# A change to a kernel

A Trainium2 kernel in Tile for eight cores. Each change is traced through the code before it is run; then its result is given, and at the end why.

## The inputs

From the reference program:

~~~python
kernel_name = 'mk_recurrent_d1_jaxref_r4_9cc255'
~~~

The reference program's inputs, by name, type and shape, before any split over the cores:

~~~text
L0_attn_u: bfloat16 [8, 1024, 256]
L0_attn_D: bfloat16 [256]
L0_attn_Lambda_re: bfloat16 [64]
L0_attn_Lambda_im: bfloat16 [64]
L0_attn_log_dt: bfloat16 [256]
L0_attn_W_re: bfloat16 [256, 64]
L0_attn_W_im: bfloat16 [256, 64]
L0_ffn_w_gate: bfloat16 [704, 256]
L0_ffn_w_up: bfloat16 [704, 256]
L0_ffn_w_down: bfloat16 [256, 704]
~~~

## The kernel

This version passes the check below. Lines that stand in the diff are not repeated here, as marked.

~~~python
import numpy as np
import ml_dtypes
import concourse.bass as bass
from concourse import mybir
AF = mybir.ActivationFunctionType
OP = mybir.AluOpType
AX = mybir.AxisListType
BF = mybir.dt.bfloat16
F32 = mybir.dt.float32
F16 = mybir.dt.float16
I16 = mybir.dt.int16
N_CORES = 8
GROUPS = [list(range(N_CORES))]
SHARD = ("core_a", "core_b", "hbm")
L, H, I, NS, LK = 1024, 256, 704, 64, 128
HC = H // N_CORES
IC = I // N_CORES
MAGIC = 1.5 * 2.0**32
FP_ONE = 2.0**14
def input_shard_spec():
    return {
        "L0_attn_u": (SHARD, None, None),
        "L0_attn_D": (SHARD,),
        "L0_attn_log_dt": (SHARD,),
        "L0_attn_W_re": (SHARD, None),
        "L0_attn_W_im": (SHARD, None),
        "L0_ffn_w_gate": (SHARD, None),
        "L0_ffn_w_up": (SHARD, None),
        "L0_ffn_w_down": (SHARD, None),
    }
def _constants():
# ... lines 32 to 43 stand in the diff
    out = outs[0]
    ident_np, kr_np, halves_np = _constants()
    ident_d = nc.inline_tensor(ident_np, name="cident")
    kr_d = nc.inline_tensor(kr_np, name="ckr")
    halves_d = nc.inline_tensor(halves_np, name="chalves")
    groups = [(0, 2), (2, 2), (4, 2), (6, 1), (7, 1)]
    NG = len(groups)
# ... lines 51 to 58 stand in the diff
        wd_all = keep.tile([128, 6, 8, HC], BF, name="wd_all")
        xa = keep.tile([128, 8, 8, HC], BF, name="xa")
        s_all = keep.tile([128, 8, 8, HC], BF, name="s_all")
# ... lines 62 to 75 stand in the diff
        nc.sync.dma_start(out=wgu[:, 1, :], in_=ins["L0_ffn_w_up"][:, :])
        xin = ins["L0_attn_u"][0].rearrange("(j p) c -> p j c", p=128)
        S.dma_start(out=x[:, 0:4, :], in_=xin[:, 0:4, :])
        S.dma_start(out=x[:, 4:8, :], in_=xin[:, 4:8, :])
        nc.sync.dma_start(out=idj[:], in_=ident_d[:, :])
# ... lines 81 to 91 stand in the diff
        G.dma_start(out=dd[:, :], in_=ins["L0_attn_D"][:].unsqueeze(0))
        m23 = 1.5 * 2.0**23
        m23c = keep.tile([128, 1], F32, name="m23c")
        V.memset(m23c[:], m23)
        zero = keep.tile([HC, 128], BF, name="zero")
        V.memset(zero[:], 0.0)
        e0 = keep.tile([1, 8], BF, name="e0")
        V.memset(e0[:], 0.0)
        V.memset(e0[:, 0:1], 1.0)
        dpad = keep.tile([1, HC, 16], BF, name="dpad")
        V.memset(dpad[:], 0.0)
        wdT = keep.tile([128, 3, 2, HC], BF, name="wdT")
        V.memset(wdT[:], 0.0)
        hq = [keep.tile([128, 2, 736], BF, name=f"hq{i}") for i in range(2)]
        for i in range(2):
            V.memset(hq[i][:, :, I:736], 0.0)
        for t in (0, 2):
            nc.sync.dma_start(out=kp[:, 128 * t : 128 * t + 128], in_=zero[:])
        pat = "p (b k e) -> p b k e"
        with tc.collective(
            replica_groups=GROUPS,
# ... lines 113 to 119 stand in the diff
                r1 = work.tile([128, nb], F32, name=f"r1{tag}")
                rs = work.tile([128, nb, 2], BF, name=f"rs{tag}")
                t16 = work.tile([128, n], F16, name=f"t16{tag}")
                V.tensor_reduce(
# ... lines 124 to 244 stand in the diff
                        pr[:, i, :], lhsT=flip, rhs=xn[:, j : j + 2, :].rearrange("p a b -> p (a b)"),
                        start=True, stop=True,
# ... lines 247 to 384 stand in the diff
                )
                cc.wait_inc(cc.sems[4 + g], inc, acquire=[every[g][:]])
                for t in range(n):
                    j = j0 + t
                    nc.sync.dma_start(
# ... lines 390 to 413 stand in the diff
~~~

## The check

Each version is built for the chip and then run in the instruction-level simulator with its race detector on. The run must end, and the outputs must be finite and agree with the reference within bounds. A version can fail by a data race, a semaphore race, a deadlock, NaN or inf, wrong values, a read of memory that it has not written, or a refusal by the build. The simulator fills memory that was never written with NaN and refuses most reads of bytes that still belong to an earlier tile. Tile gives a tile its slot at its first write; tiles of one tag take their slots in the order in which the code first writes them, while other ready work may be reordered; a deadlock over slots is found when the kernel is built. The race detector takes semaphore waits and drains, with what follows from them, as order. Queue order serves between TensorE's matmuls and transposes, except in the row-tile case below; on another engine it does not order a compute instruction's write after an earlier compute instruction's read, whatever the distance. It also counts as data races, when nothing orders them, two engines on one PSUM bank and 32-partition quadrant, reads included; two matmuls from different row tiles of one tiling mode into one bank and quadrant; and two Pool instructions in which different Q7 cores both read or both write the same 16 partitions, the cores being counted from each operand's start partition. A wait on an engine's compute instruction covers its earlier compute instructions. Most reads of SBUF or PSUM bytes last written under another tensor's name are refused, padding included.

## Change 1, to the kernel above

~~~diff
--- before.py
+++ after.py
@@ -32,12 +32,14 @@
     ident = np.concatenate([np.eye(128), np.eye(128)[::-1]], axis=1).astype(ml_dtypes.bfloat16)
     mul = np.concatenate([np.arange(16), 16 * np.arange(8), 16 * np.arange(8)])
     ph = np.array([[0.25] * 24 + [0.5] * 8, [0.0] * 16 + [0.5] * 8 + [0.75] * 8])
-    kr = np.zeros((HC + 2, HC, 32), np.float32)
-    kr[np.arange(HC), np.arange(HC)] = mul
-    kr[HC], kr[HC + 1] = ph[0], ph[1]
-    halves = np.zeros((2, 128), np.float32)
-    halves[0, :64], halves[1, 64:] = 1.0, 1.0
-    return ident, kr.reshape(HC + 2, -1), halves
+    kr = np.zeros((3 * HC + 2, HC, 32))
+    for i in range(3):
+        kr[HC * i + np.arange(HC), np.arange(HC)] = mul
+    kr[3 * HC], kr[3 * HC + 1] = ph[0], ph[1]
+    halves = np.zeros((2, 2, 128))
+    halves[0, 0, :64], halves[1, 0, 64:] = 1.0, 1.0
+    bf = ml_dtypes.bfloat16
+    return ident, kr.reshape(3 * HC + 2, -1).astype(bf), halves.reshape(2, -1).astype(bf)
 def kernel(tc, ins, outs):
     nc = tc.nc
     V, S, T, G = nc.vector, nc.scalar, nc.tensor, nc.gpsimd
@@ -51,8 +53,7 @@
     with (
         tc.sbuf_pool(name="keep", bufs=1) as keep,
         tc.sbuf_pool(name="work", bufs=2) as work,
-        tc.psum_pool(name="psa", bufs=2) as psa,
-        tc.psum_pool(name="psb", bufs=1) as psb,
+        tc.psum_pool(name="ps", bufs=2) as ps,
         tc.tile_pool(name="dram", bufs=1, space=bass.MemoryType.DRAM) as dram,
     ):
         wgu_all = keep.tile([128, 4, 8, IC], BF, name="wgu_all")
@@ -62,14 +63,14 @@
         every = [keep.tile([128, 8, n * H], BF, name=f"every{g}") for g, (_, n) in enumerate(groups)]
         kp = dram.tile([HC, 384], BF, name="kp")
         idj = keep.tile([128, 256], BF, name="idj")
-        kr = keep.tile([HC + 2, HC * 32], F32, name="kr")
-        kl = keep.tile([HC + 2, 128], F32, name="kl")
+        kr = keep.tile([3 * HC + 2, HC * 32], BF, name="kr")
+        kl = keep.tile([3 * HC + 2, 2, 128], BF, name="kl")
         x = keep.tile([128, 8, H], BF, name="x")
         wgu = keep.tile([IC, 2, H], BF, name="wgu")
         wd = keep.tile([2 * HC, 352], BF, name="wd")
         wri = keep.tile([HC, 2, 2, NS], BF, name="wri")
-        ldt = keep.tile([HC, 1], BF, name="ldt")
-        lam = keep.tile([HC, 2, 2, NS], BF, name="lam")
+        ldt = keep.tile([3 * HC, 1], BF, name="ldt")
+        lam = keep.tile([3 * HC, 2, 2, NS], BF, name="lam")
         dd = keep.tile([1, HC], BF, name="dd")
         S.preload_act_table_set("natural_log_exp_and_others")
         nc.sync.dma_start(out=wgu[:, 0, :], in_=ins["L0_ffn_w_gate"][:, :])
@@ -81,11 +82,12 @@
         ident, flip = idj[:, 0:128], idj[:, 128:256]
         nc.sync.dma_start(out=wd[:, :], in_=ins["L0_ffn_w_down"][:, :].rearrange("r (h k) -> (r h) k", h=2))
         nc.sync.dma_start(out=kr[:], in_=kr_d[:, :])
-        G.dma_start(out=ldt[:, :], in_=ins["L0_attn_log_dt"][:].unsqueeze(1))
+        for i in range(3):
+            G.dma_start(out=ldt[HC * i : HC * i + HC, :], in_=ins["L0_attn_log_dt"][:].unsqueeze(1))
         for i, nm in enumerate(("L0_attn_Lambda_re", "L0_attn_Lambda_im")):
-            src = ins[nm][:].unsqueeze(0).unsqueeze(0).to_broadcast([HC, 2, NS])
-            G.dma_start(out=lam[:, i], in_=src)
-        G.dma_start(out=kl[HC : HC + 2, :], in_=halves_d[:, :])
+            src = ins[nm][:].unsqueeze(0).unsqueeze(0).to_broadcast([3 * HC, 2, NS])
+            S.dma_start(out=lam[:, i], in_=src)
+        G.dma_start(out=kl[3 * HC :].rearrange("p a b -> p (a b)"), in_=halves_d[:, :])
         for d in range(2):
             G.dma_start(out=wri[:, 0, d, :], in_=ins["L0_attn_W_re"][:, :])
             G.dma_start(out=wri[:, 1, d, :], in_=ins["L0_attn_W_im"][:, :])
@@ -113,7 +115,7 @@
             shared_outs=[wgu_all[:], wd_all[:], xa[:], s_all[:]] + [e[:] for e in every],
             sems=4 + NG,
         ) as cc:
-            def codes(src, p, n, tag):
+            def codes(src, p, n, tag, dsts):
                 nb = n // 16
                 am = work.tile([128, nb], F32, name=f"am{tag}")
                 sc = work.tile([128, nb, 2], BF, name=f"sc{tag}")
@@ -124,121 +126,110 @@
                     am[:p], src.rearrange("p (b j) -> p b j", j=16), axis=AX.X, op=OP.max,
                     apply_absolute_value=True,
                 )
+                yield
                 V.tensor_scalar(
                     sc[:p], am[:p].unsqueeze(2).to_broadcast([p, nb, 2]),
                     FP_ONE / 6.0, FP_ONE * 1e-12, OP.mult, OP.max,
                 )
+                yield
                 V.reciprocal(r1[:p], sc[:p, :, 0])
+                yield
                 V.tensor_copy(rs[:p], r1[:p].unsqueeze(2).to_broadcast([p, nb, 2]))
+                yield
                 V.tensor_tensor(
                     t16[:p].rearrange(pat, k=8, e=2), src.rearrange(pat, k=8, e=2),
                     rs[:p].unsqueeze(2).to_broadcast([p, nb, 8, 2]), OP.mult,
                 )
+                yield
                 ti = t16[:p].bitcast(I16)
                 V.tensor_scalar(ti, ti, MAGIC, MAGIC, OP.add, OP.subtract)
-                return t16, sc
-            def scaled(dst, t16, sc, p):
-                nb = sc.shape[1]
-                V.tensor_tensor(
-                    dst.rearrange(pat, k=8, e=2), t16.rearrange(pat, k=8, e=2),
-                    sc.unsqueeze(2).to_broadcast([p, nb, 8, 2]), OP.mult,
-                )
+                yield
+                m = n // len(dsts)
+                for i, dst in enumerate(dsts):
+                    V.tensor_tensor(
+                        dst.rearrange(pat, k=8, e=2),
+                        t16[:p, i * m : (i + 1) * m].rearrange(pat, k=8, e=2),
+                        sc[:p, i * m // 16 : (i + 1) * m // 16].unsqueeze(2).to_broadcast(
+                            [p, m // 16, 8, 2]
+                        ),
+                        OP.mult,
+                    )
+                    yield
+            def weave(steps, fill):
+                fill = list(fill)
+                for _ in steps:
+                    if fill:
+                        fill.pop(0)()
+                for f in fill:
+                    f()
             wguq = keep.tile([IC, 2 * H], BF, name="wguq")
-            t16, sc = codes(wgu[:].rearrange("p a b -> p (a b)"), IC, 2 * H, "w1")
-            scaled(wguq[:], t16[:IC], sc[:IC], IC)
             wguT = keep.tile([128, 4, IC], BF, name="wguT")
-            pt = psb.tile([128, 4, IC], BF, name="tp")
-            for kt in range(2):
-                for gu in range(2):
-                    T.transpose(
-                        pt[:, 2 * kt + gu, :],
-                        wguq[:, gu * H + kt * 128 : gu * H + kt * 128 + 128],
-                        ident[:IC, :IC],
-                    )
-            S.copy(wguT[:], pt[:])
-            inc0 = cc.remote_dma_broadcast_einops(
-                wgu_all[:], wguT[:], remote_sem=cc.sems[0], repeat="R p a m -> S p a R m"
-            )
-            cc.wait_inc(cc.sems[0], inc0, acquire=[wgu_all[:]])
+            wdq = keep.tile([2 * HC, 352], BF, name="wdq")
             st = keep.tile([128, 8, 6], F32, name="st")
             ag = keep.tile([128, 8, 2], F32, name="ag")
             rstd = keep.tile([128, 8], F32, name="rstd")
             nmr = keep.tile([128, 8], F32, name="nmr")
             xn = keep.tile([128, 8, H], BF, name="xn")
             xs = keep.tile([128, 8, 8, HC], BF, name="xs")
-            for q in range(2):
-                js = range(4 * q, 4 * q + 4)
-                jq = slice(4 * q, 4 * q + 4)
-                for j in js:
-                    V.bn_stats(st[:, j, :], x[:, j, :])
-                for j in js:
-                    V.bn_aggr(ag[:, j, :], st[:, j, :])
-                V.tensor_scalar(rstd[:, jq], ag[:, jq, 1], 1e-5, None, OP.add)
-                S.activation(rstd[:, jq], rstd[:, jq], AF.Ln)
-                S.activation(rstd[:, jq], rstd[:, jq], AF.Exp, scale=-0.5)
-                V.scalar_tensor_tensor(
-                    nmr[:, jq], ag[:, jq, 0], -1.0, rstd[:, jq], OP.mult, OP.mult
-                )
-                for j in js:
-                    S.activation(
-                        xn[:, j, :], x[:, j, :], AF.Identity,
-                        bias=nmr[:, j : j + 1], scale=rstd[:, j : j + 1],
-                    )
-            NK = HC * 32
-            dt = keep.tile([HC, 1], F32, name="dt")
-            nl = keep.tile([HC, 128], F32, name="nl")
-            lamf = lam[:].rearrange("p i a b -> p i (a b)")
-            S.activation(dt[:], ldt[:], AF.Exp)
-            S.activation(nl[:], lamf[:, 0, :], AF.Exp)
-            G.tensor_scalar(kl[:HC, :], lamf[:, 1, :], 1.0 / (2 * np.pi), dt[:, 0:1], OP.mult, OP.mult)
-            G.tensor_scalar(nl[:], nl[:], dt[:, 0:1], None, OP.mult)
-            pth = psa.tile([128, 3, 512], F32, name="big")
-            pdc = psa.tile([128, 3, 512], F32, name="big")
-            for q in range(2):
-                cq = slice(512 * q, 512 * q + 512)
-                T.matmul(pth[:, q, :], lhsT=kl[:], rhs=kr[:, cq], start=True, stop=True)
-                T.matmul(pdc[:, q, :], lhsT=nl[:], rhs=kr[:HC, cq], start=True, stop=True)
+            xq = keep.tile([128, 8, H], BF, name="xq")
+            xqT = keep.tile([128, 2, 8, 128], BF, name="xqT")
+            dt = keep.tile([3 * HC, 1], F32, name="dt")
+            kv = keep.tile([3 * HC, 2, 128], F32, name="kv")
+            kres = keep.tile([3 * HC, 2, 128], F32, name="kres")
             mag = keep.tile([128, 2, 512], F16, name="mag")
             rnd = keep.tile([128, 2, 512], F32, name="rnd")
             rr = keep.tile([128, 2, 512], F32, name="rr")
             sn = keep.tile([128, 2, 512], F16, name="sn")
-            S.activation(rnd[:], pth[:, 0:2, :], AF.Identity, bias=m23c[:, 0:1])
-            S.activation(mag[:], pdc[:, 0:2, :], AF.Exp, scale=-1.0)
-            V.scalar_tensor_tensor(rr[:], rnd[:], m23, pth[:, 0:2, :], OP.subtract, OP.subtract)
-            S.preload_act_table_set("silu_and_others")
-            S.activation(sn[:], rr[:], AF.Sin, scale=-6.2831845)
-            wdq = keep.tile([2 * HC, 352], BF, name="wdq")
-            t16, sc = codes(wd[:], 2 * HC, 352, "w2")
-            scaled(wdq[:], t16[: 2 * HC], sc[: 2 * HC], 2 * HC)
-            pt2 = psb.tile([128, 3, 2 * HC], BF, name="ob")
-            for c, w in enumerate((128, 128, 96)):
-                T.transpose(pt2[:w, c, :], wdq[:, 128 * c : 128 * c + w], ident[: 2 * HC, : 2 * HC])
-            for c0, c1, w in ((0, 2, 128), (2, 3, 96)):
-                S.copy(
-                    wdT[:w, c0:c1], pt2[:w, c0:c1].rearrange("p c (r h) -> p c h r", h=2)
-                )
-            inc1 = cc.remote_dma_broadcast_einops(
-                wd_all[:], wdT[:].rearrange("p c h r -> p (c h) r"),
-                remote_sem=cc.sems[1], repeat="R p a m -> S p a R m",
-            )
-            xq = keep.tile([128, 8, H], BF, name="xq")
-            xqT = keep.tile([128, 2, 8, 128], BF, name="xqT")
-            for g in range(2):
-                t16, sc = codes(
-                    xn[:, 4 * g : 4 * g + 4, :].rearrange("p a b -> p (a b)"), 128, 4 * H, "x"
-                )
-                scaled(
-                    xq[:, 4 * g : 4 * g + 4, :].rearrange("p a b -> p (a b)"), t16[:], sc[:], 128
-                )
-                px = psb.tile([128, 2, 4, 128], BF, name="tp")
+            z = keep.tile([128, HC, 32], BF, name="z")
+            v12 = keep.tile([128, HC, 2, 8], BF, name="v12")
+            vv = keep.tile([128, HC, 8], BF, name="vv")
+            taps = keep.tile([8, HC, 16], BF, name="taps")
+            toep = keep.tile([128, HC, 256], BF, name="toep")
+            sa = keep.tile([128, 8, 8, HC], BF, name="sa")
+            def stat(j):
+                return lambda: V.bn_stats(st[:, j, :], x[:, j, :])
+            def aggr(q):
+                def f():
+                    for j in range(4 * q, 4 * q + 4):
+                        V.bn_aggr(ag[:, j, :], st[:, j, :])
+                return f
+            def ln_scale(q):
+                jq = slice(4 * q, 4 * q + 4)
+                def f():
+                    V.tensor_scalar(rstd[:, jq], ag[:, jq, 1], 1e-5, None, OP.add)
+                    S.activation(rstd[:, jq], rstd[:, jq], AF.Ln)
+                    S.activation(rstd[:, jq], rstd[:, jq], AF.Exp, scale=-0.5)
+                return f
+            def ln_shift(q):
+                jq = slice(4 * q, 4 * q + 4)
+                return lambda: V.scalar_tensor_tensor(
+                    nmr[:, jq], ag[:, jq, 0], -1.0, rstd[:, jq], OP.mult, OP.mult
+                )
+            def norm_dve(j):
+                V.tensor_scalar(
+                    xn[:, j, :], x[:, j, :], ag[:, j, 0:1], rstd[:, j : j + 1], OP.subtract, OP.mult
+                )
+            def norm_act(j):
+                S.activation(
+                    xn[:, j, :], x[:, j, :], AF.Identity,
+                    bias=nmr[:, j : j + 1], scale=rstd[:, j : j + 1],
+                )
+            def x_codes(g):
+                gj = slice(4 * g, 4 * g + 4)
+                return codes(
+                    xn[:, gj, :].rearrange("p a b -> p (a b)"), 128, 4 * H, "x",
+                    [xq[:, gj, :].rearrange("p a b -> p (a b)")],
+                )
+            def x_transpose(g):
+                px = ps.tile([128, 2, 4, 128], BF, name="tp")
                 for j in range(4):
                     for kt in range(2):
                         T.transpose(
-                            px[:, kt, j, :], xq[:, 4 * g + j, 128 * kt : 128 * kt + 128], ident[:]
+                            px[:, kt, j, :], xq[:, 4 * g + j, 128 * kt : 128 * kt + 128], ident
                         )
-                S.copy(xqT[:, :, 4 * g : 4 * g + 4, :], px[:])
-            for q in range(2):
-                pr = psa.tile([128, 3, 512], F32, name="big")
+                return lambda: S.copy(xqT[:, :, 4 * g : 4 * g + 4, :], px[:])
+            def x_flip(q):
+                pr = ps.tile([128, 2, 512], F32, name="big")
                 for i in range(2):
                     j = 4 * q + 2 * i
                     T.matmul(
@@ -247,138 +238,76 @@
                     )
                 S.copy(
                     xs[:, :, 4 * q : 4 * q + 4, :].rearrange("p s j c -> p j s c"),
-                    pr[:, 0:2, :].rearrange("p a b -> p (a b)").rearrange(
-                        "p (j s c) -> p j s c", j=4, s=8
-                    ),
-                )
-            inc2 = cc.remote_dma_broadcast_einops(
-                xa[:].rearrange("p r j c -> p r (j c)"), xs[:].rearrange("p s j c -> p s (j c)"),
-                remote_sem=cc.sems[2], rearrange="R P S F -> S P R F",
-            )
-            cc.wait_inc(cc.sems[1], inc1, acquire=[wd_all[:]])
-            cc.wait_inc(cc.sems[2], inc2, acquire=[xa[:]])
-            z = keep.tile([128, HC, 32], BF, name="z")
-            V.tensor_tensor(
-                z[:].rearrange("p h m -> p (h m)"), mag[:].rearrange("p a b -> p (a b)"),
-                sn[:].rearrange("p a b -> p (a b)"), OP.mult,
-            )
-            pw = psb.tile([128, 2, HC], BF, name="ob")
-            for q in range(2):
-                T.transpose(
-                    pw[:, q, :], wri[:, q].rearrange("p a b -> p (a b)"), ident[:HC, :HC]
-                )
-            v12 = keep.tile([128, HC, 2, 8], BF, name="v12")
-            vv = keep.tile([128, HC, 8], BF, name="vv")
-            V.tensor_tensor(
-                v12[:], z[:, :, 16:32].rearrange("p h (q a) -> p h q a", q=2),
-                pw[:].rearrange("p q h -> p h q").unsqueeze(3).to_broadcast([128, HC, 2, 8]), OP.mult,
-            )
-            V.tensor_tensor(vv[:], v12[:, :, 0, :], v12[:, :, 1, :], OP.add)
-            G.tensor_copy(dpad[:, :, 0], dd[:])
-            pk = psb.tile([8, HC, 16], F32, name="ob")
-            T.matmul(
-                pk[:].rearrange("p h b -> p (h b)"), lhsT=e0[:],
-                rhs=dpad[:].rearrange("p h b -> p (h b)"), start=True, stop=False,
-            )
-            for h in range(HC):
-                T.matmul(
-                    pk[:, h, :], lhsT=vv[:, h, :], rhs=z[:, h, 0:16], start=False, stop=h == HC - 1
-                )
-            taps = keep.tile([8, HC, 16], BF, name="taps")
-            S.copy(taps[:], pk[:])
-            kpv = kp[:]
-            nc.sync.dma_start(
-                out=kpv.rearrange("h (t a b) -> t a h b", t=3, a=8)[1], in_=taps[:]
-            )
-            toep = keep.tile([128, HC, 256], BF, name="toep")
-            for i in range(2):
-                nc.sync.dma_start(
-                    out=toep[:, 16 * i : 16 * i + 16, :],
-                    in_=bass.AP(
-                        kpv.tensor, kpv.offset + 16 * i * 384 + 1, [[1, 128], [384, 16], [1, 256]]
-                    ),
-                )
-            sa = keep.tile([128, 8, 8, HC], BF, name="sa")
-            def convolve():
-                for i in range(2):
-                    pc = psa.tile([128, 3, 512], F32, name="big")
-                    pcf = pc[:].rearrange("p a b -> p (a b)")[:, 0:1024]
-                    pcv = pcf.rearrange("p (h b j) -> p h b j", h=16, b=8)
-                    for hh in range(16):
-                        h = 16 * i + hh
-                        T.matmul(
-                            pcv[:, hh], lhsT=toep[:, h, 0:128], rhs=xa[:, :, :, h],
-                            start=True, stop=False,
-                        )
-                        T.matmul(
-                            pcv[:, hh, :, 1:8], lhsT=toep[:, h, 128:256], rhs=xa[:, :, 0:7, h],
-                            start=False, stop=True,
-                        )
-                    S.copy(
-                        sa[:, :, :, 16 * i : 16 * i + 16].rearrange("p b j h -> p (b j) h"),
-                        pcf.rearrange("p (h f) -> p f h", h=16),
-                    )
-                inc = cc.remote_dma_broadcast_einops(
-                    s_all[:].rearrange("p r j c -> p r (j c)"),
-                    sa[:].rearrange("p s j c -> p s (j c)"),
-                    remote_sem=cc.sems[3], rearrange="R P S F -> S P R F",
-                )
-                cc.wait_inc(cc.sems[3], inc, acquire=[s_all[:]])
-            hs, pos = {}, {}
-            def stage_a(g):
+                    pr[:].rearrange("p a b -> p (a b)").rearrange("p (j s c) -> p j s c", j=4, s=8),
+                )
+            hs, pos, gts, gtu = {}, {}, {}, {}
+            def stage_a(g, t):
                 j0, n = groups[g]
-                hh = hs[g] = work.tile([128, 2, I], BF, name="hh")
-                for t in range(n):
-                    pg = psa.tile([128, 3, 512], F32, name="big")
+                for half, name in ((0, "sg"), (1, "up")):
+                    pg = ps.tile([128, 2, 512], F32, name="big")
                     pgf = pg[:].rearrange("p a b -> p (a b)")
                     for kt in range(2):
-                        wv = wgu_all[:, 2 * kt : 2 * kt + 2].rearrange("p a r m -> p (a r m)")
-                        for c0, c1 in ((0, 512), (512, 1024), (1024, 1408)):
+                        wv = wgu_all[:, 2 * kt + half].rearrange("p r m -> p (r m)")
+                        for c0, c1 in ((0, 512), (512, I)):
                             T.matmul(
                                 pgf[:, c0:c1], lhsT=xqT[:, kt, j0 + t, :], rhs=wv[:, c0:c1],
                                 start=kt == 0, stop=kt == 1,
                             )
-                    sg = work.tile([128, I], BF, name="sg")
-                    up = work.tile([128, I], BF, name="up")
-                    S.activation(sg[:], pgf[:, 0:I], AF.Silu)
-                    S.copy(up[:], pgf[:, I : 2 * I])
-                    V.tensor_tensor(hh[:, t, :], sg[:], up[:], OP.mult)
+                    dst = work.tile([128, I], BF, name=name)
+                    if half == 0:
+                        S.activation(dst[:], pgf[:, 0:I], AF.Silu)
+                        gts[g, t] = dst
+                    else:
+                        S.copy(dst[:], pgf[:, 0:I])
+                        gtu[g, t] = dst
+            def hprod(g, t):
+                def f():
+                    if g not in hs:
+                        hs[g] = work.tile([128, 2, I], BF, name="hh")
+                    V.tensor_tensor(hs[g][:, t, :], gts[g, t][:], gtu[g, t][:], OP.mult)
+                return f
             def stage_b(g):
                 n = groups[g][1]
-                t16, sc = codes(
-                    hs[g][:].rearrange("p a b -> p (a b)")[:, 0 : n * I], 128, n * I, f"h{n}"
-                )
-                for t in range(n):
-                    scaled(
-                        hq[g % 2][:, t, 0:I], t16[:, t * I : (t + 1) * I],
-                        sc[:, 44 * t : 44 * t + 44], 128,
-                    )
+                return codes(
+                    hs[g][:].rearrange("p a b -> p (a b)")[:, 0 : n * I], 128, n * I, f"h{n}",
+                    [hq[g % 2][:, t, 0:I] for t in range(n)],
+                )
             def stage_c(g):
                 n = groups[g][1]
-                po = pos[g] = psb.tile([128, 2, H], F32, name="ob")
+                po = pos[g] = ps.tile([128, 2, H], F32, name="ob")
+                hTs = []
                 for t in range(n):
-                    ph = psb.tile([128, 6, 128], BF, name="tp")
+                    ph = ps.tile([128, 6, 128], BF, name="tp")
                     for c in range(6):
                         k0 = 352 * (c % 2) + 128 * (c // 2)
                         T.transpose(ph[:, c, :], hq[g % 2][:, t, k0 : k0 + 128], ident)
                     hT = work.tile([128, 6, 128], BF, name="hT")
                     S.copy(hT[:], ph[:])
+                    hTs.append(hT)
+                for t in range(n):
                     for c in range(6):
                         T.matmul(
-                            po[:, t, :], lhsT=hT[:, c, :],
+                            po[:, t, :], lhsT=hTs[t][:, c, :],
                             rhs=wd_all[:, c].rearrange("p r m -> p (r m)"),
                             start=c == 0, stop=c == 5,
                         )
+                gs = pos[g] = keep.tile([128, n, H], BF, name=f"gs{g}")
+                S.activation(gs[:], po[:, 0:n], AF.Silu)
             def stage_d(g):
                 j0, n = groups[g]
-                gs = work.tile([128, n, H], BF, name=f"gs{n}")
-                S.activation(gs[:], pos[g][:, 0:n], AF.Silu)
-                ob = work.tile([128, n, H], BF, name=f"obuf{n}")
+                gs = pos[g]
+                ob = keep.tile([128, n, H], BF, name=f"ob{g}")
                 gv = gs[:].rearrange("p j (r c) -> p j r c", r=8)
-                V.tensor_tensor(
-                    gv, gv, s_all[:, :, j0 : j0 + n, :].rearrange("p r j c -> p j r c"), OP.mult
-                )
-                V.tensor_tensor(ob[:], gs[:], x[:, j0 : j0 + n, :], OP.add)
+                def mul():
+                    V.tensor_tensor(
+                        gv, gv, s_all[:, :, j0 : j0 + n, :].rearrange("p r j c -> p j r c"), OP.mult
+                    )
+                def add():
+                    V.tensor_tensor(ob[:], gs[:], x[:, j0 : j0 + n, :], OP.add)
+                    send(g, ob)
+                return [mul, add]
+            def send(g, ob):
+                j0, n = groups[g]
                 inc = cc.remote_dma_broadcast_einops(
                     every[g][:], ob[:].rearrange("p a b -> p (a b)"),
                     remote_sem=cc.sems[4 + g], repeat="R p f -> S p R f",
@@ -390,24 +319,180 @@
                         out=out[:, 128 * j : 128 * j + 128, :].rearrange("r p c -> p r c"),
                         in_=every[g][:, :, t * H : (t + 1) * H],
                     )
-            stage_a(0)
-            stage_b(0)
-            stage_a(1)
-            stage_c(0)
-            convolve()
-            stage_b(1)
-            stage_a(2)
-            stage_c(1)
-            stage_d(0)
-            stage_b(2)
-            stage_a(3)
-            stage_c(2)
-            stage_d(1)
-            stage_b(3)
-            stage_a(4)
-            stage_c(3)
-            stage_d(2)
-            stage_b(4)
-            stage_c(4)
-            stage_d(3)
-            stage_d(4)
+            def convolve(i):
+                pc = ps.tile([128, 2, 512], F32, name="big")
+                pcf = pc[:].rearrange("p a b -> p (a b)")
+                pcv = pcf.rearrange("p (h b j) -> p h b j", h=16, b=8)
+                for hh in range(16):
+                    h = 16 * i + hh
+                    T.matmul(
+                        pcv[:, hh], lhsT=toep[:, h, 0:128], rhs=xa[:, :, :, h], start=True, stop=False
+                    )
+                    T.matmul(
+                        pcv[:, hh, :, 1:8], lhsT=toep[:, h, 128:256], rhs=xa[:, :, 0:7, h],
+                        start=False, stop=True,
+                    )
+                S.copy(
+                    sa[:, :, :, 16 * i : 16 * i + 16].rearrange("p b j h -> p (b j) h"),
+                    pcf.rearrange("p (h f) -> p f h", h=16),
+                )
+            ET = mybir.EngineType
+            order = tc.manual_schedule(engines={ET.PE, ET.Activation, ET.DVE, ET.Pool})
+            with order:
+                lamf = lam[:].rearrange("p i a b -> p i (a b)")
+                S.activation(dt[:], ldt[:], AF.Exp)
+                S.activation(kv[:, 1, :], lamf[:, 0, :], AF.Exp)
+                G.tensor_scalar(
+                    kv[:, 0, :], lamf[:, 1, :], 1.0 / (2 * np.pi), dt[:, 0:1], OP.mult, OP.mult
+                )
+                G.tensor_scalar(kv[:, 1, :], kv[:, 1, :], dt[:, 0:1], None, OP.mult)
+                G.tensor_copy(kl[: 3 * HC], kv[:])
+                G.tensor_tensor(kres[:], kv[:], kl[: 3 * HC], OP.subtract)
+                for i in (1, 2):
+                    G.tensor_copy(kl[HC * i : HC * i + HC], kres[HC * i : HC * i + HC])
+                G.tensor_tensor(kres[2 * HC :], kres[2 * HC :], kl[2 * HC : 3 * HC], OP.subtract)
+                G.tensor_copy(kl[2 * HC : 3 * HC], kres[2 * HC :])
+                G.tensor_copy(dpad[:, :, 0], dd[:])
+                weave(
+                    codes(wgu[:].rearrange("p a b -> p (a b)"), IC, 2 * H, "w1", [wguq[:]]),
+                    [stat(0), stat(1), stat(2), stat(3), aggr(0), ln_scale(0)],
+                )
+                pt = ps.tile([128, 4, IC], BF, name="tp")
+                for kt in range(2):
+                    for gu in range(2):
+                        T.transpose(
+                            pt[:, 2 * kt + gu, :],
+                            wguq[:, gu * H + kt * 128 : gu * H + kt * 128 + 128],
+                            ident[:IC, :IC],
+                        )
+                S.copy(wguT[:], pt[:])
+                inc0 = cc.remote_dma_broadcast_einops(
+                    wgu_all[:], wguT[:], remote_sem=cc.sems[0], repeat="R p a m -> S p a R m"
+                )
+                cc.wait_inc(cc.sems[0], inc0, acquire=[wgu_all[:]])
+                stat(4)()
+                stat(5)()
+                ln_shift(0)()
+                norm_dve(0)
+                norm_dve(1)
+                norm_act(2)
+                norm_act(3)
+                stat(6)()
+                stat(7)()
+                aggr(1)()
+                ln_scale(1)()
+                pth = ps.tile([128, 2, 512], F32, name="big")
+                pdc = ps.tile([128, 2, 512], F32, name="big")
+                for q in range(2):
+                    T.matmul(
+                        pth[:, q, :], lhsT=kl[:, 0, :], rhs=kr[:, 512 * q : 512 * q + 512],
+                        start=True, stop=True,
+                    )
+                for q in range(2):
+                    T.matmul(
+                        pdc[:, q, :], lhsT=kl[:, 1, :], rhs=kr[:, 512 * q : 512 * q + 512],
+                        start=True, stop=True,
+                    )
+                pw = ps.tile([128, 2, HC], BF, name="ob")
+                for q in range(2):
+                    T.transpose(
+                        pw[:, q, :], wri[:, q].rearrange("p a b -> p (a b)"), ident[:HC, :HC]
+                    )
+                S.activation(rnd[:], pth[:], AF.Identity, bias=m23c[:, 0:1])
+                S.activation(mag[:], pdc[:], AF.Exp, scale=-1.0)
+                w2 = codes(wd[:], 2 * HC, 352, "w2", [wdq[:]])
+                step2 = lambda: next(w2, None)
+                weave(x_codes(0), [step2] * 4 + [ln_shift(1)] + [step2] * 3)
+                for _ in w2:
+                    pass
+                for j in range(4, 8):
+                    norm_act(j)
+                S.preload_act_table_set("silu_and_others")
+                x_transpose(0)()
+                pt2 = ps.tile([128, 3, 2 * HC], BF, name="ob")
+                for c, w in enumerate((128, 128, 96)):
+                    T.transpose(
+                        pt2[:w, c, :], wdq[:, 128 * c : 128 * c + w], ident[: 2 * HC, : 2 * HC]
+                    )
+                for c0, c1, w in ((0, 2, 128), (2, 3, 96)):
+                    S.copy(wdT[:w, c0:c1], pt2[:w, c0:c1].rearrange("p c (r h) -> p c h r", h=2))
+                inc1 = cc.remote_dma_broadcast_einops(
+                    wd_all[:], wdT[:].rearrange("p c h r -> p (c h) r"),
+                    remote_sem=cc.sems[1], repeat="R p a m -> S p a R m",
+                )
+                V.scalar_tensor_tensor(rr[:], rnd[:], m23, pth[:], OP.subtract, OP.subtract)
+                S.activation(sn[:], rr[:], AF.Sin, scale=-6.2831845)
+                stage_a(0, 0)
+                x_flip(0)
+                stage_a(0, 1)
+                x_flip(1)
+                inc2 = cc.remote_dma_broadcast_einops(
+                    xa[:].rearrange("p r j c -> p r (j c)"), xs[:].rearrange("p s j c -> p s (j c)"),
+                    remote_sem=cc.sems[2], rearrange="R P S F -> S P R F",
+                )
+                cc.wait_inc(cc.sems[1], inc1, acquire=[wd_all[:]])
+                cc.wait_inc(cc.sems[2], inc2, acquire=[xa[:]])
+                def tap0():
+                    V.tensor_tensor(
+                        z[:].rearrange("p h m -> p (h m)"), mag[:].rearrange("p a b -> p (a b)"),
+                        sn[:].rearrange("p a b -> p (a b)"), OP.mult,
+                    )
+                def tap1():
+                    V.tensor_tensor(
+                        v12[:], z[:, :, 16:32].rearrange("p h (q a) -> p h q a", q=2),
+                        pw[:].rearrange("p q h -> p h q").unsqueeze(3).to_broadcast([128, HC, 2, 8]),
+                        OP.mult,
+                    )
+                def tap2():
+                    V.tensor_tensor(vv[:], v12[:, :, 0, :], v12[:, :, 1, :], OP.add)
+                weave(x_codes(1), [tap0, lambda: None, tap1, tap2, hprod(0, 0), lambda: None, hprod(0, 1)])
+                pk = ps.tile([8, HC, 16], F32, name="ob")
+                T.matmul(
+                    pk[:].rearrange("p h b -> p (h b)"), lhsT=e0[:],
+                    rhs=dpad[:].rearrange("p h b -> p (h b)"), start=True, stop=False,
+                )
+                for h in range(HC):
+                    T.matmul(
+                        pk[:, h, :], lhsT=vv[:, h, :], rhs=z[:, h, 0:16],
+                        start=False, stop=h == HC - 1,
+                    )
+                S.copy(taps[:], pk[:])
+                kpv = kp[:]
+                nc.sync.dma_start(
+                    out=kpv.rearrange("h (t a b) -> t a h b", t=3, a=8)[1], in_=taps[:]
+                )
+                for i in range(2):
+                    nc.sync.dma_start(
+                        out=toep[:, 16 * i : 16 * i + 16, :],
+                        in_=bass.AP(
+                            kpv.tensor, kpv.offset + 16 * i * 384 + 1,
+                            [[1, 128], [384, 16], [1, 256]],
+                        ),
+                    )
+                stage_a(1, 0)
+                x_transpose(1)()
+                stage_a(1, 1)
+                weave(stage_b(0), [lambda: None, lambda: None, hprod(1, 0), lambda: None, hprod(1, 1)])
+                stage_a(2, 0)
+                stage_c(0)
+                stage_a(2, 1)
+                weave(stage_b(1), [hprod(2, 0), lambda: None, hprod(2, 1)])
+                convolve(0)
+                stage_a(3, 0)
+                convolve(1)
+                inc3 = cc.remote_dma_broadcast_einops(
+                    s_all[:].rearrange("p r j c -> p r (j c)"),
+                    sa[:].rearrange("p s j c -> p s (j c)"),
+                    remote_sem=cc.sems[3], rearrange="R P S F -> S P R F",
+                )
+                cc.wait_inc(cc.sems[3], inc3, acquire=[s_all[:]])
+                stage_c(1)
+                stage_a(4, 0)
+                weave(stage_b(2), [hprod(3, 0), hprod(4, 0)] + stage_d(0))
+                stage_c(2)
+                weave(stage_b(3), [lambda: None] + stage_d(1))
+                stage_c(3)
+                weave(stage_b(4), [lambda: None, lambda: None] + stage_d(2))
+                stage_c(4)
+                for f in stage_d(3) + stage_d(4):
+                    f()
~~~

### Trace

**Step 1. Hunks in order.**
- `_constants`: `kr` becomes 98 rows of bf16 and `halves` becomes [2, 256] bf16.
- Pools: `psa`/`psb` merge into `ps`, `bufs=2`, with tags `big`, `tp`, `ob`.
- Tiles: `kr` and `kl` have 98 partitions in bf16; `ldt` and `lam` have 96 partitions.
- Loads: three copies of `ldt`; `lam` moves to the ScalarE queue; `kl[96:98]` is loaded.
- `codes` becomes a generator with `dsts`; `weave` is added.
- The old body becomes helpers: `stat`, `aggr`, `ln_scale`, `norm_*`, `x_codes`, `x_transpose`, `x_flip`, `stage_a(g, t)`, `hprod`, `stage_b`, `stage_c`, `stage_d`, `send`, `convolve(i)`.
- `tc.manual_schedule(engines={PE, Activation, DVE, Pool})` wraps the emission, in a new order. Semaphores 0 to 3 and 4+g keep their roles.

**Step 2. PSUM space.** `big` is [128, 2, 512] F32, 4 KiB or 2 banks, twice: 4 banks. `tp` at most holds 2·4·128·2 = 2048 bytes, 1 bank, twice. `ob` holds 2·256·4 = 2048 bytes (`pk`: 32·16·4 = 2048), 1 bank, twice. 4+2+2 = 8, exactly the eight banks. `stage_a` columns 0–512 and 512–704 each stay in one bank.

**Step 3. The phase matmul.** Does every row of `kl` have a writer? Rows 0–95 come from `G.tensor_copy(kl[: 3 * HC], kv[:])`. Rows 32–63 and 64–95 are then replaced by residuals. Rows 96–97 come from the DMA of `halves_d`, whose second half is zero, so `pdc` gets no phase. `kr` repeats `mul` three times; its values up to 240 in steps of 1 or 16, and the phases, are exact in bf16. High, middle and low parts sum to nearly the F32 value. `dt` covers 96 partitions because `ldt` is loaded three times. The numbers hold.

**Step 4. Pool instructions.** `kl[HC*i:...]` starts at partition 32 or 64, so other Q7 cores serve those partitions than in the 96-partition copy. Each such step is tied to its predecessor by data: `kres` is computed from `kl`, the copies read `kres`, the second subtraction reads the copied `kl[64:96]`, and the last copy reads that result. Those are read-after-write dependencies, and Tile generates the semaphores for them. No Pool operand lies in PSUM.

**Step 5. Slots of `big` and `ob` under fixed order.** `pth` and `pdc` take both `big` slots. The third tile is in `stage_a(0, 0)` and needs `pth` or `pdc` free; the last reader of `pth`, `V.scalar_tensor_tensor(rr[:], ... pth[:] ...)`, is emitted just before. For `ob`, `pw`, then `pt2`, then `pk`: `pk` needs `pw` or `pt2` free, and `tap1` reads `pw` in the preceding weave. Neither blocks.

**Step 6. Slots of `sg` and `up`.** Tiles go (0,0), (0,1), (1,0), (1,1), (2,0), (2,1), (3,0), (4,0). `stage_a(1, 0)` needs (0,0) released: `hprod(0, 0)` is in the `x_codes(1)` weave before it. `stage_a(2, 0)` and `(2, 1)` need `hprod(1, 0)` and `(1, 1)`, in the weave of `stage_b(0)`. `stage_a(3, 0)` and `(4, 0)` need `hprod(2, 0)` and `(2, 1)`, in the weave of `stage_b(1)`. Each release precedes its taker.

**Step 7. Slots of `hh`.** `work` has `bufs=2`, and `hprod` allocates `hs[g] = work.tile([128, 2, I], BF, name="hh")` on the group's first product. Do at most two groups live at once?
- `hs[0]`: slot 0, first written in the `x_codes(1)` weave; last read by step 5 of `stage_b(0)`.
- `hs[1]`: slot 1, written by `hprod(1, 0)` inside the weave of `stage_b(0)`; last read in `stage_b(1)`.
- `hs[2]`: written by `hprod(2, 0)` inside the weave of `stage_b(1)`. `stage_b(0)` has finished with `hs[0]`, so slot 0 is free.
- `hs[3]`: written by `hprod(3, 0)` inside the weave of `stage_b(2)`. `stage_b(1)` has finished with `hs[1]`, so slot 1 is free.
- `hs[4]`: written by `hprod(4, 0)` in that same weave. The slots hold `hs[2]` and `hs[3]`.

**Step 8. The order in that weave.** The line is `weave(stage_b(2), [hprod(3, 0), hprod(4, 0)] + stage_d(0))`. `weave` takes one generator step, then pops one fill:
1. `tensor_reduce` reads `hs[2]`; then `hprod(3, 0)` writes `hs[3]`.
2. `V.tensor_scalar(sc...)`; then `hprod(4, 0)` writes `hs[4]`, which needs a slot.
3. `V.reciprocal`; then the `mul` of `stage_d(0)`.
4. `V.tensor_copy(rs...)`; then `add` with `send`.
5. `V.tensor_tensor(t16..., src...)`, the last read of `hs[2]`.

`hs[2]` is released only after item 5. `hs[3]` is read only in `stage_b(3)`, later still. So `hprod(4, 0)` waits for a VectorE instruction placed after it.

**Step 9. Could the scheduler lift item 5 over item 2?** The block is under `order`, whose set contains `ET.DVE`; this pins VectorE to the written order, which is what such a schedule is for. VectorE's queue is also strict FIFO in the Trainium skill's PSUM page, so an instruction blocked at its head holds those behind it. Item 5 has an input from item 4 (`rs`), also behind `hprod(4, 0)`. The cycle depends on no timing. The earlier weaves differ: each brings in only one new group, whereas this one brings in two because groups 3 and 4 have n = 1.

**Step 10. Remaining places.** `hq[0]` is rewritten by `stage_b(2)` after `stage_c(0)` read it, tracked by Tile. The `hT` list holds at most two tiles, matching two slots. `gs` and `ob` in `keep` total 8 KiB per partition, small growth. `stage_d(0)` follows `wait_inc` on `cc.sems[3]`. The internals of `manual_schedule` are not printed, but nothing printed grants `hh` a third slot.

**Step 11. Weighing.** The `hh` cycle of steps 7–9 is certain under the pinned order and would be found while the kernel is built, ahead of any simulated race or value. Expected: a slot deadlock, `hprod(4, 0)` waiting for `hs[2]`, whose last reader sits behind it on VectorE.

Verdict before the run: it deadlocks (chance of passing: 9 in 100).

### Result

The version deadlocked.

~~~text
concourse.bass_interp.DeadlockException: Deadlock detected!
Tile hh_675 (needed by I-676, InstTensorTensor from kernel.py::267) is waiting for a slot of tag 'hh' (without tag= or offset=, a tile's tag is its name) of pool 'work' (bufs=2); all of that tag's slots are held by hh_524, hh_672.
If the tiles on a line above must be live at the same time, raise bufs= for their tag or give some of them another tag.
Core 0, ins I-677, InstReciprocal from kernel.py::135 deadlocked waiting for instruction I-676, InstTensorTensor from kernel.py::267 to start in instruction I-677
Core 0, ins I-678, InstTensorTensor from kernel.py::302 deadlocked waiting for instruction I-677, InstReciprocal from kernel.py::135 to start in instruction I-678
Core 0, ins I-679, InstTensorCopy from kernel.py::137 deadlocked waiting for instruction I-677, InstReciprocal from kernel.py::135 to complete in instruction I-679
Core 0, ins I-679, InstTensorCopy from kernel.py::137 deadlocked waiting for instruction I-678, InstTensorTensor from kernel.py::302 to start in instruction I-679
Core 0, ins I-680, InstTensorTensor from kernel.py::306 deadlocked waiting for instruction I-678, InstTensorTensor from kernel.py::302 to complete in instruction I-680
Core 0, ins I-680, InstTensorTensor from kernel.py::306 deadlocked waiting for instruction I-679, InstTensorCopy from kernel.py::137 to start in instruction I-680
Core 0, ins I-681, InstRemoteDMABroadcastHostgenTriggerAnt from kernel.py::311 deadlocked waiting for instruction I-680, InstTensorTensor from kernel.py::306 to complete in instruction I-681
Core 0, ins I-682, InstRemoteWaitInc from kernel.py::315 deadlocked waiting for instruction I-681, InstRemoteDMABroadcastHostgenTriggerAnt from kernel.py::311 to complete in instruction I-682
Core 0, ins I-683, InstDMACopy from kernel.py::318 deadlocked waiting for instruction I-682, InstRemoteWaitInc from kernel.py::315 to complete in instruction I-683
Core 0, ins I-684, InstDMACopy from concourse/kernel
~~~

## Trying a fix

Steps 7 and 8 found it. `hh_675` is `hs[4]`, needed by I-676, `hprod(4, 0)`; `hh_524` and `hh_672` are `hs[2]` and `hs[3]`. I-677, the reciprocal, waits for I-676 to start. A repair must place `hprod(4, 0)` after the `t16` product, the last reader of `hs[2]`.

~~~diff
--- before.py
+++ after.py
@@ -489,5 +489,5 @@
                 stage_c(1)
                 stage_a(4, 0)
-                weave(stage_b(2), [hprod(3, 0), hprod(4, 0)] + stage_d(0))
+                weave(stage_b(2), [hprod(3, 0), lambda: None] + stage_d(0) + [hprod(4, 0)])
                 stage_c(2)
                 weave(stage_b(3), [lambda: None] + stage_d(1))
~~~

The fifth fill now runs after the fifth step, the `t16` product, so `hs[2]` is done when `hs[4]` takes its slot. `mul` and `add` keep their places, and no later tile needs the `sg` and `up` slots of (4, 0). No space is added. The deadlock may have hidden a race or a wrong value in the Pool splitting of `kl` or the new PSUM order; the recount finds neither, so passing is likelier than not. Chance of passing: 80 in 100.

The patched version passed the check.

The run confirms that the patched version passes the check, which includes the split `kl` values and the PSUM order that the forecast named as risks; it was not run on a chip. The patch cures the fault and adds no waiting instruction. It gives up one interleaving, since the second fill is now empty and `hprod(4, 0)` comes three fills later. The printed code shows no other weave that first writes two groups. The "must" of the try is too strong: the message also names a larger `bufs=` or another tag, either of which would give `hs[4]` a slot without moving `hprod(4, 0)`.

## Why change 1 failed

The rule that decides the case is that a tile waits at its first write for a free slot of its tag. The check's description and the message both state it. Before the change, each `stage_a(g+1)` was written after `stage_b(g)`, so the previous group's last read always came before the next `hh` tile, and two slots sufficed.

On a chip. The build stops while the instructions are being ordered, so no program exists and nothing reaches a chip.

The trace in hindsight. The verdict before the run was right, and for the right cause. Steps 7 and 8 decided it, and the patched version changed only the order that step 8 lists.

Step 3 is false in "values up to 240": `mul` is `np.arange(16)` and `16 * np.arange(8)` twice, so the largest value is 16 · 7 = 112, still exact in bf16.

Step 4 is false in "Each such step is tied to its predecessor by data": the `i = 2` copy reads `kres` from the subtraction and nothing from the `i = 1` copy. The two use disjoint partitions, 32–63 and 64–95, so no fault follows.

Step 9 leaned on the unprinted `manual_schedule`; the message settles that VectorE kept the written order.

To carry over. When a change pins an engine's order and interleaves producers with a consumer, count for each tag the tiles first written before the last read of the oldest, and compare that with `bufs`. Here one-tile groups put two new `hh` tiles into one weave.
